# A change to a kernel

A Trainium2 kernel in raw Bass. Each change is traced through the code before it is run; then its result is given, and at the end why.

## The inputs

From the reference program:

~~~python
kernel_name = 'mk_seq_preln_d2_jaxref_r4_6d495f'
~~~

The reference program's inputs, by name, type and shape:

~~~text
L0_attn_hidden_states: float32 [8, 1024, 256]
L0_attn_Wq: float32 [256, 256]
L0_attn_bq: float32 [256]
L0_attn_Wk: float32 [256, 256]
L0_attn_bk: float32 [256]
L0_attn_Wv: float32 [256, 256]
L0_attn_bv: float32 [256]
L0_attn_Wo: float32 [256, 256]
L0_attn_bo: float32 [256]
L0_attn_rel_W: float32 [3, 512]
L0_attn_rel_b: float32 [3]
L0_attn_logical_bias: float32 [16, 3]
L0_attn_gate_W: float32 [16, 256]
L0_attn_gate_b: float32 [16]
L0_ffn_weight_fp8: float32 [256, 256]
L0_ffn_bias: float32 [256]
L0_ffn_input_scale: float32 [1]
L0_ffn_weight_scale: float32 [1]
L1_attn_ln1_w: float32 [256]
L1_attn_in_proj_w: float32 [1024, 256]
L1_attn_conv_w: float32 [512, 1, 4]
L1_attn_conv_b: float32 [512]
L1_attn_x_proj_w: float32 [48, 512]
L1_attn_dt_proj_w: float32 [512, 16]
L1_attn_dt_proj_b: float32 [512]
L1_attn_A_log: float32 [512, 16]
L1_attn_Dp: float32 [512]
L1_attn_out_proj_w: float32 [256, 512]
L1_attn_ln2_w: float32 [256]
L1_attn_fc_w: float32 [1024, 256]
L1_attn_proj_w: float32 [256, 1024]
L1_ffn_w_gate: int32 [768, 256]
L1_ffn_w_up: int32 [768, 256]
L1_ffn_w_down: int32 [256, 768]
~~~

## The kernel

This version passes the check below. Parts that the changes do not touch are left out, as marked.

~~~python
import concourse.bass as bass
from concourse import mybir
from concourse.alu_op_type import AluOpType as ALU
from contextlib import ExitStack
ACT = mybir.ActivationFunctionType
F32 = mybir.dt.float32
BF16 = mybir.dt.bfloat16
I32 = mybir.dt.int32
U32 = mybir.dt.uint32
P = 128
BIG = 3.0e38
LN_EPS = 1e-5
B, S, D = 8, 1024, 256
NT = S // P
TILES = B * NT
DC = D // P
H = 16
HD = D // H
HG = 4
Q_PART = [0, 0, 0, 1, 1, 2]
K_PART = [0, 1, 2, 0, 1, 0]
KROWS = HD * len(Q_PART)
def wait(eng, sem, value):
    if isinstance(value, int) and value <= 0:
        return
    eng.wait_ge(sem, value)
def alone(eng, sem, value, own):
    if isinstance(value, int) and value <= 0:
        return
    eng.wait_ge(sem, value)
    eng.sem_inc(own, 1)
def attention(nc, x_in, wqk, wvg, bqk, rows, ident_in, parts_d, x_out):
# ... lines 33 to 36 left out
    NPH, NDH = len(POOL_HEADS), len(DVE_HEADS)
    LAG = 2
    TINY, HUGE = 1e-15, 1e15
    NAT = 2 * HG
    with ExitStack() as ctx:
        sb = lambda name, shape, dt=F32: ctx.enter_context(nc.sbuf_tensor(name, shape, dt))
        sem = lambda name: ctx.enter_context(nc.semaphore(name))
        psum = lambda name, shape: ctx.enter_context(nc.psum_tensor(name, shape, F32))
        ident = sb("ident", [P, P])
        w_qk = sb("w_qk", [P, DC, 2 * D])
        w_vg = sb("w_vg", [P, DC, D + H + 6])
        w_o = sb("w_o", [P, DC, D])
        w_dj = sb("w_dj", [P, DC, 2, P])
        b_qk = sb("b_qk", [P, 4])
        row = sb("row", [P, 2 * D + H + 3 + 3 * H])
        b_v, b_o = row[:, 0:D], row[:, D:2 * D]
        b_g = row[:, 2 * D:2 * D + H + 3]
        lbk = row[:, 2 * D + H + 3:2 * D + H + 3 + 3 * H].rearrange("p (k h) -> p k h", k=3)
# ... lines 55 to 61 stand in the diff
        rho = sb("rho", [P, H])
        csgn = sb("csgn", [P, H])
        cdT = sb("cdT", [P, DC])
        sgT = sb("sgT", [P, DC])
# ... lines 66 to 70 left out
        mhalf = sb("mhalf", [P, 1])
# ... lines 72 to 79 left out
        small = sb("small", [P, 2 * NT, H + 2])
        K6 = sb("K6", [KROWS, H, S], BF16)
        V = [sb(f"V{i}", [P, NT, H, 2 * HD]) for i in range(2)]
        Dj = sb("Dj", [P, 2, 2 * S])
        Q6 = [sb(f"Q6_{i}", [KROWS, H, P], BF16) for i in range(2)]
        R = [[sb(f"R{i}_{k}", [P, S]) for k in range(2)] for i in range(2)]
        RT = sb("RT", [P, S])
        R2 = sb("R2", [P, S])
# ... lines 88 to 99 stand in the diff
        ps_o = psum("ps_o", [P, HG, P])
        ps_m = psum("ps_m", [P, 4 * P])
        w_in = sem("w_in")
        w_ready = sem("w_ready")
        w_step = sem("w_step")
        x_in_s = sem("x_in_s")
        x_free = sem("x_free")
        ln_step = sem("ln_step")
        rstd_ok = sem("rstd_ok")
        pm = sem("pm")
        pm_free = sem("pm_free")
        om = sem("om")
        om_free = sem("om_free")
        hi_ok = sem("hi_ok")
        rem_ok = sem("rem_ok")
        mid_ok = sem("mid_ok")
        lo_ok = sem("lo_ok")
        parts_w = sem("parts_w")
        k6_in = sem("k6_in")
        q6_in = sem("q6_in")
        ge_ok = sem("ge_ok")
        gp_ok = sem("gp_ok")
        gate_ok = sem("gate_ok")
        kap_ok = sem("kap_ok")
        a12_ok = sem("a12_ok")
        v_ok = sem("v_ok")
        cur_ok = sem("cur_ok")
        rel_step = sem("rel_step")
        rel_d = sem("rel_d")
        rel_exp = sem("rel_exp")
        rel_sum = sem("rel_sum")
        rel_y0 = sem("rel_y0")
        rel_t = sem("rel_t")
        rel_y = sem("rel_y")
        p_ok = sem("p_ok")
# ... lines 135 to 138 left out
        eT_ok = sem("eT_ok")
        gT_ok = sem("gT_ok")
# ... lines 141 to 145 left out
        pv_ok = sem("pv_ok")
        o_ok = sem("o_ok")
        rinv_ok = sem("rinv_ok")
# ... lines 149 to 155 stand in the diff
        def pool_rem(pool, p):
            alone(pool, hi_ok, p + 1, pool_own)
            nc.gpsimd.tensor_tensor(qkf[:], qkf[:], parts[:, 0], ALU.subtract).then_inc(rem_ok, 1)
        def pool_lo(pool, p):
            alone(pool, mid_ok, p + 1, pool_own)
            nc.gpsimd.tensor_tensor(parts[:, 2], qkf[:], parts[:, 1], ALU.subtract).then_inc(lo_ok, 1)
        def pool_rel(pool, t, k, n):
            alone(pool, rel_step, 2 * t + 2, pool_own)
            d = Dj[:, n:n + 1, bass.ds(((t // NT) % 2) * S, S)].rearrange("p a s -> p (a s)")
            nc.gpsimd.tensor_tensor((R[k][1], R2)[n][:], d, RT[:], ALU.subtract).then_inc(rel_d, 1)
        def pool_sum(pool, t, k, n):
            if n == 0:
                alone(pool, rel_exp, 3 * t + 3, pool_own)
                nc.gpsimd.tensor_tensor(RT[:], R[k][0][:], R[k][1][:], ALU.add).then_inc(rel_sum, 1)
            else:
                alone(pool, rel_sum, 2 * t + 1, pool_own)
                nc.gpsimd.tensor_tensor(RT[:], RT[:], R2[:], ALU.add).then_inc(rel_sum, 1)
        def pool_t(pool, t):
            alone(pool, rel_y0, 2 * t + 2, pool_own)
            nc.gpsimd.tensor_tensor(RT[:], RT[:], R2[:], ALU.mult).then_inc(rel_t, 1)
        def pool_p(pool, t, k, n):
            if n == 0:
                alone(pool, rel_y, t + 1, pool_own)
            nc.gpsimd.tensor_tensor(R[k][n][:], R[k][n][:], R2[:], ALU.mult).then_inc(p_ok, 1)
        def pool_f(pool, t, k, h):
# ... lines 181 to 185 left out
            nc.gpsimd.tensor_scalar(r[:], R[k][1][:], rho[:, h:h + 1], 0.0, ALU.mult, ALU.add).then_inc(fp_step, 1)
            alone(pool, fp_step, i + 1, pool_own)
            nc.gpsimd.tensor_tensor(r[:], r[:], R[k][0][:], ALU.add).then_inc(fp_ok, 1)
        def pool_gT(pool, p):
            alone(pool, eT_ok, p + 1, pool_own)
            nc.gpsimd.tensor_scalar(eT[:], eT[:], HUGE, 1.0, ALU.min, ALU.add).then_inc(gT_ok, 1)
        def pool_ge(pool, p):
            alone(pool, ge_ok, p + 1, pool_own)
            nc.gpsimd.tensor_scalar(ge[:], ge[:], HUGE, 1.0, ALU.min, ALU.add).then_inc(gp_ok, 1)
        def pool_kappa(pool, p, par, ib):
            alone(pool, gate_ok, p + 1, pool_own)
            nc.gpsimd.tensor_tensor(small[:, bass.ds(par * NT + ib, 1), 0:H], cn[:].unsqueeze(1), gate[:].unsqueeze(1),
                                    ALU.mult).then_inc(kap_ok, 1)
# ... lines 199 to 201 left out
        def dve_ln(dve, p, k):
            wait(dve, x_in_s, 16 * p + 16)
            nc.vector.bn_stats(stats[:], xt[:, k, :]).then_inc(ln_step, 1)
            alone(dve, ln_step, 3 * p + 1, dve_own)
            nc.vector.bn_aggr(mv[:], stats[:]).then_inc(ln_step, 1)
            dve.wait_ge(ln_step, 3 * p + 2)
            nc.vector.tensor_scalar(ve[:], mv[:, 1:2], LN_EPS, None, ALU.add).then_inc(ln_step, 1)
        def dve_xn(dve, p, k):
            wait(dve, rstd_ok, p + 1)
            nc.vector.tensor_scalar(xn[:], xt[:, k, :], mv[:, 0:1], rstd[:, 0:1],
                                    ALU.subtract, ALU.mult).then_inc(x_free, 1)
        def dve_qk(dve, p):
# ... lines 214 to 221 left out
        def dve_v(dve, p, par, ib):
            wait(dve, pm, 4 * p + 4)
            nc.vector.tensor_tensor(V[par][:, bass.ds(ib, 1), :, 0:HD].rearrange("p o h d -> p (o h) d"),
                                    ps_m[:, 0:D].rearrange("p (h d) -> p h d", d=HD),
                                    b_v.rearrange("p (h d) -> p h d", d=HD), ALU.add).then_inc(v_ok, 1)
            wait(dve, a12_ok, p)
            nc.vector.tensor_tensor(zg[:], ps_m[:, D:D + H + 2], b_misc[:], ALU.add).then_inc(pm_free, 1)
        def dve_gate(dve, p):
            wait(dve, gp_ok, p + 1)
            nc.vector.reciprocal(gate[:], ge[:]).then_inc(gate_ok, 1)
# ... lines 232 to 274 left out
        def act_xT(act, p):
            wait(act, pm, 4 * p + 1)
            nc.scalar.copy(xnT[:].rearrange("p c t -> p (c t)"), ps_m[:, 0:D]).then_inc(pm_free, 1)
# ... lines 278 to 295 left out
        def act_hi(act, p):
            wait(act, parts_w, 16 * p + 16)
            wait(act, pm_free, 4 * p + 3 + 1)
            nc.scalar.copy(parts[:, 0], qkf[:]).then_inc(hi_ok, 1)
        def act_mid(act, p):
            wait(act, rem_ok, p + 1)
            nc.scalar.copy(parts[:, 1], qkf[:]).then_inc(mid_ok, 1)
        def act_gate(act, p, par, ib):
            wait(act, pm_free, 4 * p + 4 + 1)
            wait(act, gate_ok, p)
            nc.scalar.activation(ge[:], zg[:, 0:H], ACT.Exp, scale=-1.0).then_inc(ge_ok, 1)
            nc.scalar.copy(small[:, bass.ds(par * NT + ib, 1), H:H + 2], zg[:, H:H + 2].unsqueeze(1)).then_inc(a12_ok, 1)
# ... lines 308 to 342 left out
        def pe_xT(pe, p, o_done):
            wait(pe, x_free, p + 1 + 2)
            pe_m(pe, p, 0, o_done)
            for c in range(DC):
                last = nc.tensor.transpose(ps_m[:, c * P:(c + 1) * P], xn[:, c * P:(c + 1) * P], ident[:])
            last.then_inc(pm, 1)
# ... lines 349 to 357 left out
        def pe_d(pe, p, o_done):
            pe_m(pe, p, 1, o_done)
            for i in range(2):
                for c in range(DC):
                    nc.tensor.matmul(ps_m[:, i * P:(i + 1) * P], w_dj[:, c, i, :],
                                     xnT[:, c, :], start=(c == 0), stop=(c == DC - 1))
# ... lines 364 to 369 left out
        def pe_v(pe, p, o_done):
            pe_m(pe, p, 3, o_done)
            for c in range(DC):
                last = nc.tensor.matmul(ps_m[:, 0:D + H + 2], xnT[:, c, :], w_vg[:, c, 0:D + H + 2],
                                        start=(c == 0), stop=(c == DC - 1))
            last.then_inc(pm, 1)
# ... lines 376 to 408 left out
        def pe_oT(pe, o, p_done):
            wait(pe, o_ok, o + 1)
            wait(pe, pm_free, p_done + 1)
            wait(pe, om_free, 3 * o + 1)
# ... lines 413 to 415 left out
        def pe_aT(pe, o, p_done):
            wait(pe, pm_free, p_done + 1)
            wait(pe, om_free, 3 * o + 2)
# ... lines 419 to 421 left out
        def pe_wo(pe, o, p_done):
            wait(pe, pm_free, p_done + 1)
            wait(pe, om_free, 3 * o + 3)
# ... lines 425 to 428 left out
        parts_v = parts_d.rearrange("k (m p) t -> p k m t", p=P)
        def sp_x(sp, p, k):
            alone(sp, x_in_s, 16 * p, sp_own)
            alone(sp, x_free, p + 1, sp_own)
            sp.dma_start(xt[:, k, :], x_in[bass.ds((p % TILES) * P, P), :]).then_inc(x_in_s, 16)
        def sp_parts(sp, p):
            alone(sp, parts_w, 16 * p + 16, sp_own)
            alone(sp, lo_ok, p + 1, sp_own)
            sp.dma_start(parts_v[:, :, :, bass.ds((p % TILES) * P, P)], parts[:]).then_inc(parts_w, 16)
        def sp_keys(sp, b):
            alone(sp, parts_w, 16 * NT * (b + 1) + 16, sp_own)
            for g in range(HG):
                alone(sp, k6_in, 96 * (HG * b + g), sp_own)
                alone(sp, qk_ok, H * (NT * b - 1) + HG * g + HG, sp_own)
                for s, part in enumerate(K_PART):
# ... lines 444 to 449 stand in the diff
            for s, part in enumerate(Q_PART):
                sp.dma_start(Q6[k][HD * s:HD * s + HD, :, :],
                             parts_d[part, 0:D, bass.ds(t * P, P)].rearrange("(h d) t -> d h t", d=HD)
                             ).then_inc(q6_in, 16)
        def sp_xr(sp, o):
            alone(sp, st, 16 * o, sp_own)
            sp.dma_start(xr[:], x_in[bass.ds(o * P, P), :]).then_inc(xr_in, 16)
        def sp_out(sp, o):
            alone(sp, om_free, 3 * o + 4, sp_own)
# ... lines 459 to 465 stand in the diff
                        body(eng, first + k, k, par, k, True, True, True, before=par if k else 1 - par)
                with eng.Fori(1, NT // 2 - ends) as i:
                    for k in range(2):
                        body(eng, first + 2 * i + k, k, par, 2 * i + k, True, True, True, before=par)
# ... lines 470 to 478 stand in the diff
            pairs(0, 1, 0, 0)
            with eng.Fori(0, (B - 2) // 2) as j:
                for par in (1, 0):
                    b = 2 * j + (1 if par else 2)
# ... lines 483 to 485 left out
            with eng.Fori(1, NT // 2 - 1) as i:
                for k in range(2):
                    body(eng, (B - 1) * NT + 2 * i + k, k, 1, 2 * i + k, False, True, True, before=1)
            for k in range(2):
                body(eng, TILES - 2 + k, k, 1, NT - 2 + k, False, True, k == 0, before=1)
            finish(eng)
# ... lines 492 to 503 stand in the diff
                    sp_x(sp, t + AHEAD, 1 - k)
                if look:
# ... lines 506 to 512 left out
                if batch is not None:
                    sp_keys(sp, batch)
            def finish(sp):
                sp_out(sp, TILES - 2)
# ... lines 517 to 560 stand in the diff
                for n in range(2 * look):
                    pool_rel(pool, t + 1, 1 - k, n)
                if pro:
# ... lines 564 to 586 left out
            def finish(pool):
                pool_xrb(pool, TILES - 1)
            nc.gpsimd.memset(mhalf[:], -0.5)
            for v in V:
# ... lines 591 to 612 stand in the diff
                    if u + 1 < H:
                        dve_f(dve, t, k, u + 1)
                    dve_s(dve, t, k, u)
# ... lines 616 to 633 left out
                    if look and u == 15:
                        dve_f(dve, t + 1, 1 - k, 0)
            def finish(dve):
# ... lines 637 to 649 stand in the diff
                                        w_vg[:, :, rj:rj + 1].broadcast_to([P, DC, P]), ALU.subtract)
# ... lines 651 to 707 stand in the diff
                    if u >= LAG:
                        act_at(act, t, u - LAG)
                    elif post:
# ... lines 711 to 733 left out
            def finish(act):
                for u in range(H - LAG, H):
                    act_at(act, TILES - 1, u)
                act_aT(act, TILES - 2)
                act_o(act, TILES - 1)
# ... lines 739 to 758 stand in the diff
                if u % HG in THIRDS:
                    j = (u - 7) // HG if u % HG == 3 else u // HG - 2
                    if j >= 0:
# ... lines 762 to 796 left out
            def finish(pe):
# ... lines 798 to 801 left out
                pe_wo(pe, TILES - 2, 4 * TILES + 3)
                for u in (3, 4, 5):
                    pv_step(pe, TILES, 1, 1, True, u)
# ... lines 805 to 814 stand in the diff
def norm_stats(nc, dve, x, stats, mv, ve, step, base, own):
    for i in range(G):
        last = nc.vector.bn_stats(stats[:, i, :], x[:, i, :])
    last.then_inc(step, 1)
    alone(dve, step, base + 1, own)
    for i in range(G):
        last = nc.vector.bn_aggr(mv[:, i, :], stats[:, i, :])
    last.then_inc(step, 1)
    dve.wait_ge(step, base + 2)
    nc.vector.tensor_scalar(ve[:].unsqueeze(2), mv[:, :, 1:2], LN_EPS, None, ALU.add).then_inc(step, 1)
def norm_apply(nc, dve, out, x, mv, rstd):
    for i in range(G):
        last = nc.vector.tensor_scalar(out[:, i, :], x[:, i, :], mv[:, i, 0:1], rstd[:, i:i + 1],
                                               ALU.subtract, ALU.mult)
    return last
HELD = {}
def fp8_layer(nc, x_in, w8, scales, col, bias, ident_in, x_out, xc_out, xl_out):
    HELD["fp8"] = (x_in, w8, scales, col, bias, ident_in, x_out, xc_out)
def front(nc, x_in, w8, scales, col, bias, ident_in, x_out, xc_out, w_in_d, w_x_d, w_dt_d, cols_d, made):
    with ExitStack() as ctx:
        sb = lambda name, shape, dt=F32: ctx.enter_context(nc.sbuf_tensor(name, shape, dt))
        two = lambda name, shape, dt=F32: [sb(f"{name}{i}", shape, dt) for i in range(2)]
        sem = lambda name: ctx.enter_context(nc.semaphore(name))
        EPS2 = LN_EPS * LN_EPS
        ident = sb("b_ident", [P, P])
# ... lines 840 to 849 left out
        mhalf = sb("b_mhalf", [P, 2, G])
# ... lines 851 to 870 left out
        ps_t = [ctx.enter_context(nc.psum_tensor(f"b_ps_t{i}", [P, 2, DC, P], F32)) for i in range(2)]
# ... lines 872 to 874 left out
        w_in, w_ok = sem("b_w_in"), sem("b_w_ok")
        x_in_s, x_free = sem("b_x_in"), sem("b_x_free")
# ... lines 877 to 886 left out
        pool_own, dve_own, sp_own, act_own = (sem(f"b_{e}_own") for e in ("pool", "dve", "sp", "act"))
# ... lines 888 to 904 left out
        def _(sp):
# ... lines 906 to 926 left out
            def body(i, k, s0, s1, s2, s3, s4, s5):
# ... lines 928 to 963 left out
                if s3:
                    g = i - 2
                    alone(sp, st_bT, 16 * g + 32, sp_own)
                    alone(sp, btc_ok, g + 1, sp_own)
                    sp.dma_start(by_token(made["bT"], g), bT[k][:]).then_inc(st_bT, 16)
            load(0, 0)
            load(1, 1)
            loop(sp, body)
            for done in (st_x2, st_xc):
                sp.wait_ge(done, 16 * GROUPS + 16)
            for done in (st_sz, st_xv, st_dT, st_bc, st_bT, st_dt, st_dx):
                sp.wait_ge(done, 16 * GROUPS + 32)
        @block.gpsimd
        def _(pool):
            nc.gpsimd.memset(mhalf[:], -0.5).then_inc(pool_own, 1)
            pool.wait_ge(pool_own, 1)
            pool.wait_ge(w_in, 16 * 10)
            def body(i, k, s0, s1, s2, s3, s4, s5):
                if s0:
                    alone(pool, a_step, 3 * (i + 1) + 3, pool_own)
                    nc.gpsimd.tensor_tensor(rstd[:], ve[:], mhalf[:, 0], ALU.pow).then_inc(ra_ok, 1)
                if s1:
                    alone(pool, b_step, 4 * i + 4, pool_own)
                    nc.gpsimd.tensor_tensor(rstd2[:], ve2[:], mhalf[:], ALU.pow).then_inc(rb_ok, 1)
            loop(pool, body)
        @block.vector
        def _(dve):
# ... lines 991 to 993 left out
            dve.wait_ge(w_in, 16 * 10)
            nc.vector.reciprocal(rs[:], sc[:, 0:1]).then_inc(w_ok, 1)
            nc.vector.tensor_scalar(w[:], w[:], sc[:, 1:2], None, ALU.mult).then_inc(w_ok, 1)
            dve.wait_ge(w_ok, 3)
            for done, n in ((y_free, 2), (c_ok, 4 * CH), (sx_ok, CH), (ar_ok, 2), (dx_ok, 4), (tt_ok, 8), (tx_ok, 8),
                            (i_free, 2), (t_free, 2)):
                dve.sem_inc(done, n)
            def sums(x, st, out, step, base):
                for j in range(G):
                    last = nc.vector.bn_stats(st[:, j, :], x[:, j, :])
                last.then_inc(step, 1)
# ... lines 1005 to 1007 left out
                last.then_inc(step, 1)
                dve.wait_ge(step, base + 2)
            def rate(g, k):
                dve.wait_ge(x_in_s, 16 * g + 16)
# ... lines 1012 to 1030 left out
            def add(g):
# ... lines 1032 to 1048 left out
            def convolve(g, k, m):
# ... lines 1050 to 1052 left out
                at = k * GT
# ... lines 1054 to 1059 left out
            def sizes(g, k, h):
                cut = slice(2 * h, 2 * h + 2)
# ... lines 1062 to 1288 left out
TAPS = 4
# ... lines 1290 to 1293 left out
HALF = 512
# ... lines 1295 to 1302 left out
def scans(nc, made, cols_d, ident_in, y_out):
    with ExitStack() as ctx:
        sb = lambda name, shape, dt=F32: ctx.enter_context(nc.sbuf_tensor(name, shape, dt))
        ring = lambda name, count, shape: [sb(f"{name}{i}", shape) for i in range(count)]
        sem = lambda name: ctx.enter_context(nc.semaphore(name))
        ROWS_N = (1, 5, 9, 13)
        ROWS_T = tuple(n for n in range(NS) if n not in ROWS_N)
        BY_VECTOR = ((1, 0), (5, 0), (9, 0), (9, 1), (13, 0))
        NBS, NCS, NDA, NSC, NHS, NHC = 2, 4, 4, 2, 4, 8
# ... lines 1312 to 1318 left out
        ident = sb("c_ident", [P, P])
# ... lines 1320 to 1329 left out
        pd = ctx.enter_context(nc.psum_tensor("c_pd", [P, 2, S], F32))
        ps_y = ctx.enter_context(nc.psum_tensor("c_ps_y", [P, 2, S], F32))
        w_in, w_ok = sem("c_w_in"), sem("c_w_ok")
# ... lines 1333 to 1339 left out
        pool_own, dve_own, act_own, sp_own = (sem(f"c_{e}_own") for e in ("pool", "dve", "act", "sp"))
        block = ctx.enter_context(nc.Block())
        def at(q, units, u, late=0):
# ... lines 1343 to 1592 left out
        sb = lambda name, shape, dt=F32: ctx.enter_context(nc.sbuf_tensor(name, shape, dt))
        sem = lambda name: ctx.enter_context(nc.semaphore(name))
        ident = sb("d_ident", [P, P])
# ... lines 1596 to 1603 left out
        mhalf = sb("d_mhalf", [P, G])
# ... lines 1605 to 1618 left out
        ps_t = [ctx.enter_context(nc.psum_tensor(f"d_ps_t{i}", [P, 2, DC, P], F32)) for i in range(2)]
# ... lines 1620 to 1622 left out
        w_in, w_rest, w_ok, in_s, in_free = sem("d_w_in"), sem("d_w_rest"), sem("d_w_ok"), sem("d_in"), sem("d_in_free")
# ... lines 1624 to 1626 left out
        step, r_ok, n_ok, s_ok, stored = sem("d_step"), sem("d_r_ok"), sem("d_n_ok"), sem("d_s_ok"), sem("d_stored")
        pool_own, dve_own, sp_own = (sem(f"d_{e}_own") for e in ("pool", "dve", "sp"))
# ... lines 1629 to 1857 left out
~~~

## The check

Each version is built for the chip and then run in the instruction-level simulator with its race detector on. The run must end, and the outputs must be finite and agree with the reference within bounds. A version can fail by a data race, a semaphore race, a deadlock, NaN or inf, wrong values, a read of memory that it has not written, or a refusal by the build. The simulator fills memory that was never written with NaN and refuses most reads of bytes that still belong to an earlier tile. The race detector takes semaphore waits and drains, with what follows from them, as order. Queue order serves between TensorE's matmuls and transposes, except in the row-tile case below; on another engine it does not order a compute instruction's write after an earlier compute instruction's read, whatever the distance. It also counts as data races, when nothing orders them, two engines on one PSUM bank and 32-partition quadrant, reads included; two matmuls from different row tiles of one tiling mode into one bank and quadrant; and two Pool instructions in which different Q7 cores both read or both write the same 16 partitions, the cores being counted from each operand's start partition. A wait on an engine's compute instruction covers its earlier compute instructions. Most reads of SBUF or PSUM bytes last written under another tensor's name are refused, padding included.

## Change 1, to the kernel above

~~~diff
--- before.py
+++ after.py
@@ -55,7 +55,8 @@
         b_misc = sb("b_misc", [P, H + 2])
         w_gr = sb("w_gr", [P, DC, D])
         b_gT = sb("b_gT", [P, DC])
-        lbT = sb("lbT", [P, DC, 3])
+        lbT = sb("lbT", [P, 2, DC])
+        mask = sb("mask", [P, P // HD])
         cdiff = sb("cdiff", [P, 2, H])
         cn = sb("cn", [P, H])
         cinv = sb("cinv", [P, H])
@@ -88,12 +89,33 @@
         cur = [sb(f"cur{i}", [P, H + 2]) for i in range(2)]
         rows_sb = [sb(f"srow{i}", [P, S]) for i in range(NROW)]
         nmax = sb("nmax", [P, NROW])
-        AT = [sb(f"AT{i}", [P, NT, P]) for i in range(NAT)]
+        ATS = sb("AT", [P, NAT, NT, P])
+        AT = [ATS[:, i] for i in range(NAT)]
         O4 = sb("O4", [P, HG, P])
         rinv = sb("rinv", [P, H])
         attn = sb("attn", [P, D])
         attnT = O4[:, 0:DC, :]
         xr = sb("xr", [P, D])
+        def wide(t):
+            return t[:].rearrange("p (m t) -> p m t", m=DC)
+        at_flat = ATS[:].rearrange("p a n t -> p (a n t)")
+        GX = [rows_sb[i][:].rearrange("p (i d) -> p i d", d=D) for i in range(2)]
+        GXN = [rows_sb[2 + i][:].rearrange("p (i d) -> p i d", d=D) for i in range(2)]
+        GXT = [wide(rows_sb[4 + i]) for i in range(2)]
+        GE = [wide(rows_sb[6 + i]) for i in range(2)]
+        GQK = [[wide(R[1][0]), wide(R[1][1])],
+               [at_flat[:, 6144 + S * i:6144 + S * i + S].rearrange("p (m t) -> p m t", m=DC) for i in range(2)]]
+        GPARTS = at_flat[:, 0:6144].bitcast(BF16).rearrange("p (h k m t) -> p h k m t", h=4, k=3, m=DC)
+        g_small = (xr, attn)
+        def g_view(g, start, width):
+            return g_small[g][:, start:start + 4 * width].rearrange("p (i n) -> p i n", i=4)
+        GZ = [g_view(g, 0, H + 2) for g in range(2)]
+        GGE = [g_view(g, 72, H) for g in range(2)]
+        GGATE = [g_view(g, 136, H) for g in range(2)]
+        GSTATS = [g_view(g, 200, 6) for g in range(2)]
+        GMV = [g_view(g, 224, 2) for g in range(2)]
+        GVE = [g_small[g][:, 232:236] for g in range(2)]
+        GRSTD = [g_small[g][:, 236:240] for g in range(2)]
         ps_s = psum("ps_s", [P, S])
         ps_p = psum("ps_p", [P, S])
         ps_t = psum("ps_t", [P, 2, HG, P])
@@ -149,7 +171,136 @@
         xr_in = sem("xr_in")
         xrb_ok = sem("xrb_ok")
         st = sem("st")
+        g_in = [sem(f"g_in{i}") for i in range(2)]
+        g_ln, g_rs, g_xn, g_t, g_tc = sem("g_ln"), sem("g_rs"), sem("g_xn"), sem("g_t"), sem("g_tc")
+        g_d, g_dc, g_g, g_ec, g_e1 = sem("g_d"), sem("g_dc"), sem("g_g"), sem("g_ec"), sem("g_e1")
+        g_q, g_qc, g_k, g_kc = sem("g_q"), sem("g_qc"), sem("g_k"), sem("g_kc")
+        g_hi, g_rem, g_mid, g_lo, g_st = sem("g_hi"), sem("g_rem"), sem("g_mid"), sem("g_lo"), sem("g_st")
+        g_v, g_vc, g_ge, g_gate, g_k6 = sem("g_v"), sem("g_vc"), sem("g_ge"), sem("g_gate"), sem("g_k6")
         pool_own, dve_own, sp_own, act_own = (sem(f"{e}_own") for e in ("pool", "dve", "sp", "act"))
+        def pool_g_rstd(pool, g):
+            alone(pool, g_ln, 3 * g + 3, pool_own)
+            nc.gpsimd.tensor_tensor(GRSTD[g], GVE[g], mhalf[:].broadcast_to([P, 4]), ALU.pow).then_inc(g_rs, 1)
+        def dve_g_ln(dve, g):
+            dve.wait_ge(g_in[g], 16)
+            for i in range(4):
+                last = nc.vector.bn_stats(GSTATS[g][:, i, :], GX[g][:, i, :])
+            last.then_inc(g_ln, 1)
+            alone(dve, g_ln, 3 * g + 1, dve_own)
+            for i in range(4):
+                last = nc.vector.bn_aggr(GMV[g][:, i, :], GSTATS[g][:, i, :])
+            last.then_inc(g_ln, 1)
+            dve.wait_ge(g_ln, 3 * g + 2)
+            nc.vector.tensor_scalar(GVE[g].unsqueeze(2), GMV[g][:, :, 1:2], LN_EPS, None, ALU.add).then_inc(g_ln, 1)
+        def dve_g_xn(dve, g):
+            dve.wait_ge(g_rs, g + 1)
+            for i in range(4):
+                last = nc.vector.tensor_scalar(GXN[g][:, i, :], GX[g][:, i, :], GMV[g][:, i, 0:1], GRSTD[g][:, i:i + 1],
+                                               ALU.subtract, ALU.mult)
+            last.then_inc(g_xn, 1)
+        def dve_g_qk(dve, g):
+            dve.wait_ge(g_ec, g + 1)
+            nc.vector.tensor_scalar(GE[g], GE[g], HUGE, 1.0, ALU.min, ALU.add).then_inc(g_e1, 1)
+            dve.wait_ge(g_q, g + 1)
+            dve.wait_ge(g_e1, g + 1)
+            for m in range(DC):
+                last = nc.vector.scalar_tensor_tensor(GQK[g][0][:, m, :], ps_t[:, m].rearrange("p i t -> p (i t)"),
+                                                      b_qk[:, m:m + 1], GE[g][:, m, :], ALU.add, ALU.mult)
+            last.then_inc(g_qc, 1)
+            dve.wait_ge(g_k, g + 1)
+            nc.vector.tensor_tensor(GQK[g][1], wide(ps_p), b_qk[:, DC:2 * DC].unsqueeze(2).broadcast_to([P, DC, 4 * P]),
+                                    ALU.add).then_inc(g_kc, 1)
+        def dve_g_rem(dve, g, s):
+            dve.wait_ge(g_hi, 2 * g + s + 1)
+            nc.vector.tensor_tensor(GQK[g][s], GQK[g][s], GPARTS[:, 2 * g + s, 0], ALU.subtract).then_inc(g_rem, 1)
+        def dve_g_lo(dve, g, s):
+            dve.wait_ge(g_mid, 2 * g + s + 1)
+            nc.vector.tensor_tensor(GPARTS[:, 2 * g + s, 2], GQK[g][s], GPARTS[:, 2 * g + s, 1], ALU.subtract
+                                    ).then_inc(g_lo, 1)
+        def dve_g_v(dve, g, j):
+            dve.wait_ge(g_v, 2 * g + j + 1)
+            pair = ps_s[:].rearrange("p (i n) -> p i n", i=2)
+            at = 4 * g + 2 * j
+            nc.vector.tensor_tensor(V[0][:, at:at + 2, :, 0:HD], pair[:, :, 0:D].rearrange("p i (h d) -> p i h d", d=HD),
+                                    b_v.rearrange("p (h d) -> p h d", d=HD).unsqueeze(1).broadcast_to([P, 2, H, HD]),
+                                    ALU.add).then_inc(v_ok, 2)
+            nc.vector.tensor_tensor(GZ[g][:, 2 * j:2 * j + 2, :], pair[:, :, D:D + H + 2],
+                                    b_misc[:].unsqueeze(1).broadcast_to([P, 2, H + 2]), ALU.add).then_inc(g_vc, 1)
+        def dve_g_gate(dve, g):
+            dve.wait_ge(g_ge, g + 1)
+            nc.vector.tensor_scalar(GGE[g], GGE[g], HUGE, 1.0, ALU.min, ALU.add).then_inc(g_gate, 1)
+            dve.wait_ge(g_gate, 2 * g + 1)
+            nc.vector.reciprocal(GGATE[g], GGE[g]).then_inc(g_gate, 1)
+            dve.wait_ge(g_gate, 2 * g + 2)
+            nc.vector.tensor_tensor(small[:, 4 * g:4 * g + 4, 0:H], GGATE[g], cn[:].unsqueeze(1).broadcast_to([P, 4, H]),
+                                    ALU.mult).then_inc(kap_ok, 4)
+            nc.vector.tensor_copy(small[:, 4 * g:4 * g + 4, H:H + 2], GZ[g][:, :, H:H + 2]).then_inc(a12_ok, 4)
+        def act_g_t(act, g):
+            act.wait_ge(g_t, g + 1)
+            nc.scalar.copy(GXT[g], ps_t[:].rearrange("p c i t -> p c (i t)")).then_inc(g_tc, 1)
+        def act_g_d(act, g):
+            act.wait_ge(g_d, g + 1)
+            nc.scalar.copy(Dj[:, :, 4 * P * g:4 * P * g + 4 * P], wide(ps_p)).then_inc(g_dc, 1)
+        def act_g_e(act, g):
+            act.wait_ge(g_g, g + 1)
+            for m in range(DC):
+                last = nc.scalar.activation(GE[g][:, m, :], ps_s[:, 4 * P * m:4 * P * m + 4 * P], ACT.Exp, scale=-1.0,
+                                            bias=b_gT[:, m:m + 1])
+            last.then_inc(g_ec, 1)
+        def act_g_hi(act, g, s):
+            act.wait_ge((g_qc, g_kc)[s], g + 1)
+            nc.scalar.copy(GPARTS[:, 2 * g + s, 0], GQK[g][s]).then_inc(g_hi, 1)
+        def act_g_mid(act, g, s):
+            act.wait_ge(g_rem, 2 * g + s + 1)
+            nc.scalar.copy(GPARTS[:, 2 * g + s, 1], GQK[g][s]).then_inc(g_mid, 1)
+        def act_g_ge(act, g):
+            act.wait_ge(g_vc, 2 * g + 2)
+            nc.scalar.activation(GGE[g], GZ[g][:, :, 0:H], ACT.Exp, scale=-1.0).then_inc(g_ge, 1)
+        def pe_g_t(pe, g):
+            pe.wait_ge(g_xn, g + 1)
+            if g:
+                pe.wait_ge(g_qc, g)
+            for c in range(DC):
+                for i in range(4):
+                    last = nc.tensor.transpose(ps_t[:, c, i, :], GXN[g][:, i, c * P:(c + 1) * P], ident[:])
+            last.then_inc(g_t, 1)
+        def pe_g_rows(dst, w, g, m):
+            for c in range(DC):
+                last = nc.tensor.matmul(dst, w[:, c], GXT[g][:, c, :], start=(c == 0), stop=(c == DC - 1))
+            return last
+        def pe_g_d(pe, g):
+            pe.wait_ge(g_tc, g + 1)
+            if g:
+                pe.wait_ge(g_kc, g)
+            for i in range(2):
+                last = pe_g_rows(ps_p[:, 4 * P * i:4 * P * i + 4 * P], w_dj[:, :, i, :], g, i)
+            last.then_inc(g_d, 1)
+        def pe_g_g(pe, g):
+            if g:
+                pe.wait_ge(g_vc, 2 * g)
+            for m in range(DC):
+                last = pe_g_rows(ps_s[:, 4 * P * m:4 * P * m + 4 * P], w_gr[:, :, m * P:(m + 1) * P], g, m)
+            last.then_inc(g_g, 1)
+        def pe_g_q(pe, g):
+            for m in range(DC):
+                last = pe_g_rows(ps_t[:, m].rearrange("p i t -> p (i t)"), w_qk[:, :, m * P:(m + 1) * P], g, m)
+            last.then_inc(g_q, 1)
+        def pe_g_k(pe, g):
+            pe.wait_ge(g_dc, g + 1)
+            for m in range(DC):
+                last = pe_g_rows(ps_p[:, 4 * P * m:4 * P * m + 4 * P], w_qk[:, :, D + m * P:D + (m + 1) * P], g, m)
+            last.then_inc(g_k, 1)
+        def pe_g_v(pe, g, j):
+            if j == 0:
+                pe.wait_ge(g_ec, g + 1)
+            else:
+                pe.wait_ge(g_vc, 2 * g + 1)
+            for i in range(2):
+                at = (2 * j + i) * P
+                for c in range(DC):
+                    last = nc.tensor.matmul(ps_s[:, 4 * P * i:4 * P * i + D + H + 2], GXT[g][:, c, at:at + P],
+                                            w_vg[:, c, 0:D + H + 2], start=(c == 0), stop=(c == DC - 1))
+            last.then_inc(g_v, 1)
         def pool_rstd(pool, p):
             alone(pool, ln_step, 3 * p + 3, pool_own)
             nc.gpsimd.tensor_tensor(rstd[:], ve[:], mhalf[:], ALU.pow).then_inc(rstd_ok, 1)
@@ -444,6 +595,18 @@
                     sp.dma_start(K6[HD * s:HD * s + HD, HG * g:HG * g + HG, :],
                                  parts_d[part, D + g * HG * HD:D + (g + 1) * HG * HD, bass.ds(b * S, S)
                                          ].rearrange("(h d) t -> d h t", d=HD)).then_inc(k6_in, 16)
+        def sp_first_keys(sp, half):
+            cut = slice(4 * P * half, 4 * P * half + 4 * P)
+            for g in range(HG):
+                for s, part in enumerate(K_PART):
+                    sp.dma_start(K6[HD * s:HD * s + HD, HG * g:HG * g + HG, cut],
+                                 parts_d[part, D + g * HG * HD:D + (g + 1) * HG * HD, cut
+                                         ].rearrange("(h d) t -> d h t", d=HD)).then_inc(k6_in if half else g_k6, 16)
+        def sp_g_parts(sp, g, s):
+            alone(sp, g_lo, 2 * g + s + 1, sp_own)
+            for m in range(DC):
+                sp.dma_start(parts_v[:, :, DC * s + m, 4 * P * g:4 * P * g + 4 * P], GPARTS[:, 2 * g + s, :, m]
+                             ).then_inc(g_st, 16)
         def sp_q6(sp, t, k):
             alone(sp, q6_in, 96 * t, sp_own)
             alone(sp, qk_ok, H * (t - 1), sp_own)
@@ -459,7 +622,7 @@
             sp.dma_start(x_out[bass.ds(o * P, P), :], xr[:]).then_inc(st, 16)
         def followed(t, pro):
             return t > 0 and t <= (B - 1) * NT if isinstance(t, int) else pro
-        def run(eng, start, project, body, finish, ends=False):
+        def run(eng, start, body, finish, ends=False):
             def pairs(first, start_i, par, b):
                 if start_i == 0:
                     for k in range(2):
@@ -470,9 +633,6 @@
                 for k in range(2 * ends):
                     t = first + NT - 2 + k
                     body(eng, t, k, par, NT - 2 + k, True, True, True, before=par, **({"batch": b + 1} if k else {}))
-            with eng.Fori(0, NT // 2) as i:
-                for k in range(2):
-                    project(eng, 2 * i + k, k, 0, 2 * i + k)
             start(eng)
             for k in range(2):
                 body(eng, k, k, 0, k, True, k > 0, True, before=0)
@@ -492,12 +652,16 @@
         block = ctx.enter_context(nc.Block())
         @block.sync
         def _(sp):
-            def project(sp, p, k, par, ib):
-                sp_x(sp, p + 1, 1 - k)
-                sp_parts(sp, p)
             def start(sp):
-                sp_keys(sp, 0)
+                for s in range(2):
+                    sp_g_parts(sp, 0, s)
+                alone(sp, g_st, 64, sp_own)
                 sp_q6(sp, 0, 0)
+                sp_first_keys(sp, 0)
+                for s in range(2):
+                    sp_g_parts(sp, 1, s)
+                alone(sp, g_st, 128, sp_own)
+                sp_first_keys(sp, 1)
                 sp_parts(sp, NT)
             def body(sp, t, k, par, ib, pro, post, look, before, batch=None):
                 if pro:
@@ -517,44 +681,28 @@
                 sp_xr(sp, TILES - 1)
                 sp_out(sp, TILES - 1)
                 sp.wait_ge(st, 16 * TILES)
-            for dst, src in ((w_qk[:], wqk.rearrange("(c p) n -> p c n", p=P)),
-                             (w_vg[:], wvg[:, 0:D + H + 6].rearrange("(c p) n -> p c n", p=P)),
-                             (w_o[:], wvg[:, D + H + 6:].rearrange("(c p) n -> p c n", p=P)),
-                             (b_qk[:], bqk), (row[:], rows.partition_broadcast(P)), (ident[:], ident_in)):
-                sp.dma_start(dst, src).then_inc(w_in, 16)
-            HP = P // HD
-            for h in range(HP):
-                for m in range(DC):
-                    of = 2 * D + HP * m + h
-                    sp.dma_start(b_gT[HD * h:HD * h + HD, m:m + 1], rows[of:of + 1].partition_broadcast(HD)
-                                 ).then_inc(w_in, 16)
-                    for kind in (0, 2):
-                        of = 2 * D + H + 3 + H * kind + HP * m + h
-                        sp.dma_start(lbT[HD * h:HD * h + HD, m, kind:kind + 1], rows[of:of + 1].partition_broadcast(HD)
-                                     ).then_inc(w_in, 16)
-            sp.sem_inc(parts_w, 16)
-            sp_x(sp, 0, 0)
-            run(sp, start, project, body, finish, ends=True)
+            sp.sem_inc(parts_w, 16 * NT + 16)
+            sp.sem_inc(x_in_s, 16 * NT)
+            for g in range(2):
+                sp.dma_start(GX[g], x_in[4 * P * g:4 * P * g + 4 * P, :].rearrange("(i p) d -> p i d", p=P)
+                             ).then_inc(g_in[g], 16)
+                loads = (((row[:], rows.partition_broadcast(P)), (ident[:], ident_in),
+                          (w_vg[:], wvg[:, 0:D + H + 6].rearrange("(c p) n -> p c n", p=P)), (b_qk[:], bqk)),
+                         ((w_qk[:], wqk.rearrange("(c p) n -> p c n", p=P)),
+                          (w_o[:], wvg[:, D + H + 6:].rearrange("(c p) n -> p c n", p=P))))[g]
+                for dst, src in loads:
+                    sp.dma_start(dst, src).then_inc(w_in, 16)
+            sp_x(sp, NT, 0)
+            run(sp, start, body, finish, ends=True)
         @block.gpsimd
         def _(pool):
-            def project(pool, p, k, par, ib):
-                front(pool, p)
-                pool_ge(pool, p)
-                pool_kappa(pool, p, par, ib)
-            def front(pool, p):
-                pool_rstd(pool, p)
-                pool_gT(pool, p)
-                pool_rem(pool, p)
-                pool_lo(pool, p)
             def start(pool):
-                front(pool, NT)
-                pool_rel(pool, 0, 0, 0)
-                pool_rel(pool, 0, 0, 1)
-                pool_sum(pool, 0, 0, 0)
-                pool_sum(pool, 0, 0, 1)
-                pool_t(pool, 0)
-                pool_p(pool, 0, 0, 0)
-                pool_p(pool, 0, 0, 1)
+                pool_g_rstd(pool, 0)
+                pool_rstd(pool, NT)
+                pool_g_rstd(pool, 1)
+                pool_gT(pool, NT)
+                pool_rem(pool, NT)
+                pool_lo(pool, NT)
                 pool_f(pool, 0, 0, 1)
             def body(pool, t, k, par, ib, pro, post, look, before):
                 pool_f(pool, t, k, 4)
@@ -591,22 +739,54 @@
                 nc.gpsimd.memset(v[:, :, :, HD + 1:2 * HD], 0.0)
                 nc.gpsimd.memset(v[:, :, :, HD:HD + 1], 1.0).then_inc(v_ok, 1)
             pool.wait_ge(v_ok, 2)
-            run(pool, start, project, body, finish)
+            run(pool, start, body, finish)
         @block.vector
         def _(dve):
-            def front(dve, p, k):
-                dve_ln(dve, p, k)
-                dve_xn(dve, p, k)
-                dve_qk(dve, p)
-            def project(dve, p, k, par, ib):
-                front(dve, p, k)
-                dve_v(dve, p, par, ib)
-                dve_gate(dve, p)
+            def first_rel(dve, n):
+                dve.wait_ge(rel_step, 2)
+                nc.vector.tensor_tensor((R[0][1], R2)[n][:], Dj[:, n, 0:S], RT[:], ALU.subtract).then_inc(rel_d, 1)
+            def first_sum(dve, n):
+                if n == 0:
+                    dve.wait_ge(rel_exp, 3)
+                    nc.vector.tensor_tensor(RT[:], R[0][0][:], R[0][1][:], ALU.add).then_inc(rel_sum, 1)
+                else:
+                    dve.wait_ge(rel_sum, 1)
+                    nc.vector.tensor_tensor(RT[:], RT[:], R2[:], ALU.add).then_inc(rel_sum, 1)
+            def first_t(dve):
+                dve.wait_ge(rel_y0, 2)
+                nc.vector.tensor_tensor(RT[:], RT[:], R2[:], ALU.mult).then_inc(rel_t, 1)
+            def first_p(dve, n):
+                dve.wait_ge(rel_y, 1)
+                nc.vector.tensor_tensor(R[0][n][:], R[0][n][:], R2[:], ALU.mult).then_inc(p_ok, 1)
             def start(dve):
-                front(dve, NT, 0)
+                dve_g_qk(dve, 0)
+                for s in range(2):
+                    dve_g_rem(dve, 0, s)
+                for s in range(2):
+                    dve_g_lo(dve, 0, s)
+                for j in range(2):
+                    dve_g_v(dve, 0, j)
+                dve_g_gate(dve, 0)
+                dve.wait_ge(g_dc, 2)
                 for step in range(2):
                     dve_rel(dve, 0, 0, step)
+                for n in range(2):
+                    first_rel(dve, n)
+                dve_g_qk(dve, 1)
+                dve_g_rem(dve, 1, 0)
+                first_sum(dve, 0)
+                dve_g_rem(dve, 1, 1)
+                first_sum(dve, 1)
+                for s in range(2):
+                    dve_g_lo(dve, 1, s)
+                for j in range(2):
+                    dve_g_v(dve, 1, j)
+                first_t(dve)
                 dve_y(dve, 0)
+                first_p(dve, 1)
+                first_p(dve, 0)
+                dve_qk(dve, NT)
+                dve_g_gate(dve, 1)
                 dve_f(dve, 0, 0, 0)
             def body(dve, t, k, par, ib, pro, post, look, before):
                 for u in range(H):
@@ -637,13 +817,20 @@
                 dve_out(dve, TILES - 2)
                 dve_norm(dve, TILES - 1)
                 dve_out(dve, TILES - 1)
-            dve.wait_ge(w_in, 16 * (6 + 3 * P // HD * DC))
-            nc.vector.tensor_scalar(w_qk[:, :, 0:D], w_qk[:, :, 0:D], -1.0 / HD ** 0.5, None, ALU.mult)
-            nc.vector.tensor_scalar(b_qk[:, 0:DC], b_qk[:, 0:DC], -1.0 / HD ** 0.5, None, ALU.mult)
-            nc.vector.tensor_scalar(b_gT[:], b_gT[:], -1.0, None, ALU.mult)
+            for done, n in ((x_free, NT + 2), (ln_step, 3 * NT), (rstd_ok, NT), (pm, 4 * NT), (pm_free, 4 * NT + 1),
+                            (om_free, 1), (eT_ok, NT), (gT_ok, NT), (hi_ok, NT), (rem_ok, NT), (mid_ok, NT), (lo_ok, NT),
+                            (ge_ok, NT), (gp_ok, NT), (gate_ok, NT)):
+                dve.sem_inc(done, n)
+            dve_g_ln(dve, 0)
+            dve.wait_ge(w_in, 16 * 6)
+            HP = P // HD
+            by_head = lambda t: t.rearrange("p (m h) -> p m h", h=HP)
+            def chain(step, at):
+                step.then_inc(w_step, 1)
+                dve.wait_ge(w_step, at)
             nc.vector.tensor_copy(w_gr[:].rearrange("p c (h d) -> p c h d", d=HD),
                                   w_vg[:, :, D:D + H].unsqueeze(3).broadcast_to([P, DC, H, HD]))
-            nc.vector.tensor_tensor(cdT[:], lbT[:, :, 0], lbT[:, :, 2], ALU.subtract)
+            nc.vector.reduce_sum(mask[:], ident[:].rearrange("p (h d) -> p h d", d=HD), axis=mybir.AxisListType.X)
             ri, rj = D + H, D + H + 3
             for i in range(2):
                 nc.vector.tensor_tensor(w_dj[:, :, i, :], w_vg[:, :, rj + 1 + i:rj + 2 + i].broadcast_to([P, DC, P]),
@@ -651,57 +838,75 @@
                 nc.vector.tensor_tensor(b_misc[:, H + i:H + i + 1], b_g[:, H + 1 + i:H + 2 + i], b_g[:, H:H + 1],
                                         ALU.subtract)
                 nc.vector.tensor_tensor(cdiff[:, i, :], lbk[:, i, :], lbk[:, 2, :], ALU.subtract)
-            nc.vector.tensor_copy(b_misc[:, 0:H], b_g[:, 0:H]).then_inc(w_step, 1)
-            dve.wait_ge(w_step, 1)
-            nc.vector.tensor_tensor(rinv[:, 0:DC], w_vg[:, :, ri + 1], w_vg[:, :, ri], ALU.subtract)
-            nc.vector.tensor_tensor(rinv[:, DC:2 * DC], w_vg[:, :, ri + 2], w_vg[:, :, ri], ALU.subtract
-                                    ).then_inc(w_step, 1)
-            dve.wait_ge(w_step, 2)
-            nc.vector.tensor_copy(w_vg[:, :, ri], rinv[:, 0:DC])
-            nc.vector.tensor_copy(w_vg[:, :, ri + 1], rinv[:, DC:2 * DC])
-            def chain(step, at):
-                step.then_inc(w_step, 1)
-                dve.wait_ge(w_step, at)
+            chain(nc.vector.tensor_copy(b_misc[:, 0:H], b_g[:, 0:H]), 1)
+            dve_g_xn(dve, 0)
+            spread = mask[:].unsqueeze(1).broadcast_to([P, DC, HP])
+            nc.vector.tensor_tensor(by_head(rinv[:]), by_head(b_g[:, 0:H]), spread, ALU.mult)
+            for kk in range(2):
+                nc.vector.tensor_tensor(by_head(O4[:, 0, kk * H:(kk + 1) * H]), by_head(lbk[:, 2 * kk, :]), spread, ALU.mult)
+            nc.vector.tensor_tensor(O4[:, 1, 0:DC], w_vg[:, :, ri + 1], w_vg[:, :, ri], ALU.subtract)
+            chain(nc.vector.tensor_tensor(O4[:, 1, DC:2 * DC], w_vg[:, :, ri + 2], w_vg[:, :, ri], ALU.subtract), 2)
+            nc.vector.reduce_sum(b_gT[:], by_head(rinv[:]), axis=mybir.AxisListType.X)
+            nc.vector.reduce_sum(lbT[:], O4[:, 0, 0:2 * H].rearrange("p (k m h) -> p k m h", k=2, m=DC),
+                                 axis=mybir.AxisListType.X)
+            nc.vector.tensor_copy(w_vg[:, :, ri], O4[:, 1, 0:DC])
+            chain(nc.vector.tensor_copy(w_vg[:, :, ri + 1], O4[:, 1, DC:2 * DC]), 3)
+            nc.vector.tensor_scalar(b_gT[:], b_gT[:], -1.0, None, ALU.mult).then_inc(w_ready, 1)
+            dve_ln(dve, NT, 0)
+            nc.vector.tensor_scalar(w_qk[:, :, 0:D], w_qk[:, :, 0:D], -1.0 / HD ** 0.5, None, ALU.mult)
+            nc.vector.tensor_scalar(b_qk[:, 0:DC], b_qk[:, 0:DC], -1.0 / HD ** 0.5, None, ALU.mult)
+            chain(nc.vector.tensor_tensor(cdT[:], lbT[:, 0, :], lbT[:, 1, :], ALU.subtract), 4)
             for i, (c, sgn, inv) in enumerate(((cdiff[:, 0, :], csgn, cn), (cdT[:], sgT, cdT))):
-                at = 3 + 4 * i
+                at = 5 + 4 * i
                 chain(nc.vector.tensor_scalar(sgn[:], c, 0.0, 2.0, ALU.is_ge, ALU.mult), at)
                 chain(nc.vector.tensor_scalar(sgn[:], sgn[:], 1.0, None, ALU.subtract), at + 1)
                 chain(nc.vector.tensor_tensor(inv[:], c, sgn[:], ALU.mult), at + 2)
                 chain(nc.vector.scalar_tensor_tensor(inv[:], inv[:], TINY, sgn[:], ALU.max, ALU.mult), at + 3)
             nc.vector.reciprocal(cinv[:], cn[:])
-            chain(nc.vector.reciprocal(sgT[:], cdT[:]), 11)
+            chain(nc.vector.reciprocal(sgT[:], cdT[:]), 13)
             nc.vector.tensor_tensor(rho[:], cdiff[:, 1, :], cinv[:], ALU.mult)
             nc.vector.tensor_tensor(b_qk[:, 0:DC], b_qk[:, 0:DC], sgT[:], ALU.mult)
             nc.vector.tensor_tensor(w_qk[:, :, 0:D].rearrange("p c (h d) -> p c h d", d=HD),
                                     w_qk[:, :, 0:D].rearrange("p c (h d) -> p c h d", d=HD),
                                     cinv[:].unsqueeze(1).unsqueeze(3).broadcast_to([P, DC, H, HD]), ALU.mult
                                     ).then_inc(w_ready, 1)
-            dve.wait_ge(w_ready, 1)
-            dve.sem_inc(x_free, 2)
-            dve.sem_inc(pm_free, 1)
-            dve.sem_inc(om_free, 1)
-            run(dve, start, project, body, finish)
+            dve_xn(dve, NT, 0)
+            dve_g_ln(dve, 1)
+            dve_g_xn(dve, 1)
+            dve.wait_ge(w_ready, 2)
+            run(dve, start, body, finish)
         @block.scalar
         def _(act):
-            def front(act, p):
-                act_xT(act, p)
-                act_d(act, p)
-                act_hi(act, p)
-                act_mid(act, p)
-            def project(act, p, k, par, ib):
-                act_xT(act, p)
-                act_d(act, p)
-                act_hi(act, p)
-                act_gate(act, p, par, ib)
-                act_mid(act, p)
             def start(act):
-                front(act, NT)
+                act.wait_ge(w_ready, 1)
+                act_g_t(act, 0)
+                act_xT(act, NT)
+                act_g_d(act, 0)
+                act_g_e(act, 0)
+                act_d(act, NT)
+                for s in range(2):
+                    act_g_hi(act, 0, s)
+                act_g_t(act, 1)
+                for s in range(2):
+                    act_g_mid(act, 0, s)
+                act_g_ge(act, 0)
+                act_g_d(act, 1)
                 for t in range(2):
                     act_cur(act, t, t)
-                for step in range(3):
-                    act_rel(act, 0, 0, step)
+                act_g_e(act, 1)
+                act_rel(act, 0, 0, 0)
+                act_rel(act, 0, 0, 1)
+                act_rel(act, 0, 0, 2)
+                for s in range(2):
+                    act_g_hi(act, 1, s)
+                for s in range(2):
+                    act_g_mid(act, 1, s)
                 act_y0(act, 0)
                 act_p(act, 0, 0)
+                act_hi(act, NT)
+                act_g_ge(act, 1)
+                act_mid(act, NT)
+                act.wait_ge(g_st, 16 * 8)
             def body(act, t, k, par, ib, pro, post, look, before):
                 for u in range(H):
                     act_e(act, t, u)
@@ -739,20 +944,34 @@
                 act_aT(act, TILES - 1)
             act.preload_act_table_set("natural_log_exp_and_others")
             act.sem_inc(at_ok, 2)
-            run(act, start, project, body, finish)
+            run(act, start, body, finish)
         @block.tensor
         def _(pe):
-            def front(pe, p):
-                pe_xT(pe, p, 0)
-                pe_d(pe, p, 0)
+            def start(pe):
+                pe_g_t(pe, 0)
+                pe_xT(pe, NT, 0)
+                pe.wait_ge(w_ready, 1)
+                pe_g_d(pe, 0)
+                pe_g_g(pe, 0)
+                pe_d(pe, NT, 0)
                 pe_g(pe)
+                pe.wait_ge(w_ready, 2)
+                pe_g_q(pe, 0)
+                pe_g_k(pe, 0)
+                pe_g_t(pe, 1)
+                for j in range(2):
+                    pe_g_v(pe, 0, j)
+                pe_g_d(pe, 1)
+                pe_g_g(pe, 1)
+                pe_g_q(pe, 1)
+                pe_g_k(pe, 1)
+                for j in range(2):
+                    pe_g_v(pe, 1, j)
                 for half in range(2):
-                    pe_qk_proj(pe, p, 0, half)
-            def project(pe, p, k, par, ib):
-                front(pe, p)
-                pe_v(pe, p, 0)
-            def start(pe):
-                front(pe, NT)
+                    pe_qk_proj(pe, NT, 0, half)
+                pe.wait_ge(g_k6, 16 * 24)
+                pe.wait_ge(g_qc, 2)
+                pe.wait_ge(g_vc, 4)
                 pe_s(pe, 0, 0, 0)
             THIRDS = {3: range(0, 3), 0: range(3, 6), 1: range(6, 8)}
             def pv_step(pe, t, par, before, post, u):
@@ -805,10 +1024,10 @@
                 pe_oT(pe, TILES - 1, 4 * TILES + 3)
                 pe_aT(pe, TILES - 1, 4 * TILES + 3)
                 pe_wo(pe, TILES - 1, 4 * TILES + 3)
-            pe.wait_ge(w_ready, 1)
+            pe.wait_ge(w_in, 16 * 6)
             pe.sem_inc(t_ok, 2 * NROW)
             pe.sem_inc(pv_ok, 2)
-            run(pe, start, project, body, finish)
+            run(pe, start, body, finish)
 G = 4
 GROUPS = TILES // G
 GT = G * P
~~~

### Trace

1. Hunks, in order.
 - `lbT` becomes `[P, 2, DC]`; `mask` is added.
 - `AT` becomes views of one tensor `ATS`. `GX`, `GXN`, `GXT`, `GE` are views of `rows_sb[0..7]`. `GQK`/`GPARTS` lie over `R[1]` and `ATS`; the small group buffers lie over `xr` and `attn`.
 - New `g_*` semaphores and helpers batch four tiles on `ps_t`, `ps_p`, `ps_s`.
 - `sp_first_keys` and `sp_g_parts` are added.
 - `project` is removed from `run` and from every engine.
 - Weight loads shrink to six. DVE presets fifteen semaphores; SP presets `parts_w` and `x_in_s`.
 - DVE takes over `rel`, `sum`, `t`, `p` of tile 0. ACT and PE get new starts.

2. Do the overlays fit? `ATS` has 8·8·128 = 8192 fp32. `GPARTS` takes 6144 fp32 = 12288 bf16 = 4·3·2·512. `GQK[1]` takes 6144..8192. In `xr`/`attn` the ranges are 0..72, 72..136, 136..200, 200..224, 224..232, 232..236, 236..240, all below 256. They are disjoint.

3. Do the weights keep their meaning? `mask[p,h]` sums ident over 16 columns, so it is 1 where p//16 = h. `b_gT[p,m]` then picks `b_g[8m+p//16]`, as the old DMA did. `lbT` holds kinds 0 and 2, and `cdT` subtracts them. `w_step` runs 1, 2, 3, 4, then 5..8, 9..12, 13. The writes to `w_vg` columns `ri` and `ri+1` follow the wait at 2, after the reads. PE reads `w_vg` only after `w_ready` 1. The six loads give `w_in` 96, and both DVE and PE wait 96. These values close.

4. Do the presets agree with NT = 8? `sp_x(NT)` needs `x_free` 9, preset 10. `dve_ln` needs `x_in_s` 144 = 128 + 16. `pe_xT` needs `x_free` 11, which only `dve_xn(NT)` supplies, after the presets on the same queue. `act_xT` needs `pm` 33 = 32 + one PE increment. `pe_d` needs `pm_free` 34 = 33 + `act_xT`. `act_hi(NT)` needs `parts_w` 144, the SP preset. `dve_v(NT)` needs `a12_ok` 8 = two increments of 4. `pool.wait_ge(v_ok, 2)` could meet DVE increments only if DVE ran ahead, but `dve_g_xn(0)` waits for `g_rs`, which Pool raises after that wait. No mismatch appears.

5. PSUM reuse, group 0 to group 1. `pe_g_q(0)` overwrites `ps_t` after `g_tc` 1 was waited in `pe_g_d`. `pe_g_k` waits `g_dc`. `pe_g_t(1)` waits `g_qc` 1. `pe_g_v(0,0)` waits `g_ec` 1, and `(0,1)` waits `g_vc` 1. `pe_g_d(1)` waits `g_kc` 1. `pe_g_g(1)` waits `g_vc` 2. Each matmul covers at most 512 fp32, one bank by the Trainium skill's "PSUM — Partial Sum Buffer". V outputs start at 0 and 512 with 274 columns. Each reader is waited for before the next writer.

6. Is there a cycle? DVE holds at `dve_g_gate(0)` for ACT's `g_ge` 1, which needs `g_vc` 2, already issued. DVE then waits `g_dc` 2; ACT's `act_g_d(1)` precedes `act_cur`. `dve_g_rem(1,0)` needs ACT's third hi, after `act_rel`; DVE's two `first_rel` stand earlier. `first_t` needs `act_y0`, after the ACT mids, which need the DVE rems, issued before. `dve_g_gate(1)` follows `dve_qk(NT)`, which frees `act_hi(NT)`. No cycle shows. The unseen bodies of `act_cur` and `act_rel` are not judged.

7. Overlays at the handover. `rows_sb[4]` and `[5]` are `GXT`; the f helpers follow `p_ok`, raised by `first_p` after `dve_g_v(1,1)` waited `g_v` 4, so PE has read them. `xr` is free once `dve_g_gate(0)` is done, and SP's wait on the fourth `g_lo` covers it. `ATS` is rewritten only after `act.wait_ge(g_st, 16 * 8)`. Group 1 has 4 of the 8 part DMAs, so 128 is the full count. Closed.

8. DRAM parts. `alone(sp, g_st, 64, sp_own)` is the full count of group 0's four DMAs, before `sp_q6(0)` and half 0 of the keys. The second wait, 128, precedes half 1. DRAM order holds.

9. Key loads. Half 0 raises `g_k6` 24 times, and PE waits `16 * 24` = 384, the total. Half 1 raises `k6_in` 24 times, total 384, matching `sp_keys(1)` at 96·4. Are the intermediate values safe? The old path for batch 0 was `sp_keys(sp, 0)`, which has `alone(sp, k6_in, 96 * (HG * b + g), sp_own)` before each g, so 96, 192 and 288 each meant complete groups. `sp_first_keys` has no wait between groups, so all 24 DMAs are in flight on one semaphore.

10. What does that do to value 96? With group 0 partly landed, increments from groups 1..3 can fill 96. The Trainium skill, "DMA: Bandwidth & Descriptors", says DMAs on one queue are not ordered and that a wait can pass early when two DMAs in flight share a semaphore. `g_k6` is harmless since only its total is waited for. For `k6_in`, PE's printed waits before `pe_s(pe, 0, 0, 0)` are `g_k6`, `g_qc` 2 and `g_vc` 4; none is the total of `k6_in`.

11. Which threshold does PE use inside `pe_s`? The deciding lines are left out. The printed evidence is the fence per group in `sp_keys`: a consumer waiting only for 384 per batch would need a fence at g = 0 alone, as `sp_q6` has one before its six loads. Fences at 96, 192 and 288 fit a consumer that waits per head group. With such a consumer, the wait for heads 0..3 at 96 can be met by different increments while columns 512..1023 of `K6` are still being written.

12. Weighing. Steps 2 to 8 close on counts, with no shape, space or cycle fault. The fault found is the lost per-group ordering of `k6_in`. It would be met at the first scores of tile 0, reported as a semaphore race, with the unordered `K6` read behind it. It depends on the unseen threshold: a wait for the full 384 would remove this race. The forecast is the semaphore race, held with moderate confidence.

Verdict before the run: it fails with a semaphore race (chance of passing: 42 in 100).

### Result

The version failed with a semaphore race.

~~~text
SemaphoreRace: PE (I-13424) waits for semaphore $116 k6_in >= 96, which can be met by SP (I-117) (incremented it to 16), SP (I-118) (incremented it to 32), SP (I-119) (incremented it to 48), SP (I-120) (incremented it to 64), SP (I-121) (incremented it to 80), SP (I-122) (incremented it to 96) and also by SP (I-122) (incremented it to 96), SP (I-123) (incremented it to 112), SP (I-124) (incremented it to 128), SP (I-125) (incremented it to 144), SP (I-126) (incremented it to 160), SP (I-127) (incremented it to 176): on hardware the wait may pass after either.
~~~

## Why change 1 failed

Another version passed the same check. Against the failing version:

~~~diff
--- before.py
+++ after.py
@@ -20,6 +20,7 @@
 Q_PART = [0, 0, 0, 1, 1, 2]
 K_PART = [0, 1, 2, 0, 1, 0]
 KROWS = HD * len(Q_PART)
+HELD = {}
 def wait(eng, sem, value):
     if isinstance(value, int) and value <= 0:
         return
@@ -40,7 +41,10 @@
     NAT = 2 * HG
     with ExitStack() as ctx:
         sb = lambda name, shape, dt=F32: ctx.enter_context(nc.sbuf_tensor(name, shape, dt))
-        sem = lambda name: ctx.enter_context(nc.semaphore(name))
+        HELD["done"] = []
+        def sem(name):
+            HELD["done"].append(ctx.enter_context(nc.semaphore(name)))
+            return HELD["done"][-1]
         psum = lambda name, shape: ctx.enter_context(nc.psum_tensor(name, shape, F32))
         ident = sb("ident", [P, P])
         w_qk = sb("w_qk", [P, DC, 2 * D])
@@ -598,6 +602,8 @@
         def sp_first_keys(sp, half):
             cut = slice(4 * P * half, 4 * P * half + 4 * P)
             for g in range(HG):
+                if half:
+                    alone(sp, k6_in, 96 * g, sp_own)
                 for s, part in enumerate(K_PART):
                     sp.dma_start(K6[HD * s:HD * s + HD, HG * g:HG * g + HG, cut],
                                  parts_d[part, D + g * HG * HD:D + (g + 1) * HG * HD, cut
@@ -1046,7 +1052,6 @@
         last = nc.vector.tensor_scalar(out[:, i, :], x[:, i, :], mv[:, i, 0:1], rstd[:, i:i + 1],
                                                ALU.subtract, ALU.mult)
     return last
-HELD = {}
 def fp8_layer(nc, x_in, w8, scales, col, bias, ident_in, x_out, xc_out, xl_out):
     HELD["fp8"] = (x_in, w8, scales, col, bias, ident_in, x_out, xc_out)
 def front(nc, x_in, w8, scales, col, bias, ident_in, x_out, xc_out, w_in_d, w_x_d, w_dt_d, cols_d, made):
@@ -1187,6 +1192,8 @@
                     sp.dma_start(by_token(made["bT"], g), bT[k][:]).then_inc(st_bT, 16)
             load(0, 0)
             load(1, 1)
+            for used in HELD["done"]:
+                sp.sem_clear(used)
             loop(sp, body)
             for done in (st_x2, st_xc):
                 sp.wait_ge(done, 16 * GROUPS + 16)
~~~

The message names a PE wait for `k6_in` >= 96 that two sets of six SP increments can meet: I-117 to I-122, or I-122 to I-127. In the failing version `sp_first_keys(sp, 1)` issues 4 × 6 = 24 loads, each adding 16 to `k6_in`, with nothing between groups. Group 0 is worth 6 × 16 = 96. While its loads are in flight, group 1's completions can supply part of that 96, so PE may read heads 0 to 3 of `K6` before columns 512 to 1023 have landed. In the passing kernel batch 0 went through `sp_keys(sp, 0)`, whose `alone(sp, k6_in, 96 * (HG * b + g), sp_own)` held each group until the earlier ones had fully counted.

The third hunk restores that fence for half 1: `alone(sp, k6_in, 96 * g, sp_own)`. It is a cure, since group 1 is not issued before 96 is reached. Half 0 needs none, because `g_k6` is waited for only at its total, 384. The rule is in the message and in the Trainium skill's "DMA: Bandwidth & Descriptors": two DMAs in flight sharing a semaphore can fill each other's count, and one queue does not order completions. A chip would be exposed to stale keys too; not run.

The trace in hindsight. The forecast was right. Steps 9 and 10 decided it: 24 unfenced loads on `k6_in`, with 96 open to increments of a later group. Step 11 inferred PE's per-group threshold from the fences in `sp_keys`, since PE's wait stands in left-out lines; the message settles it at 96. Step 4's `pm_free` 34 for `pe_d` rests on the left-out `pe_m`, and step 7's claim that the f helpers follow `p_ok` rests on left-out lines. Step 6 left `act_cur` and `act_rel` open. The passing version keeps those starts, so the check finds no fault in them there. The doubt in step 12, a wait for the full 384, is closed by the message.

To carry over. When a change replaces a DMA loader with a batched one on the same semaphore, check that each intermediate value a consumer may wait for is still fenced before the next group of loads is issued.
